# Order of the three attention score banks across the tensor, vector and scalar engines

A Trainium2 kernel in raw Bass, reviewed for correctness before it was run.

## The reference

~~~python
import numpy as np
import jax
import jax.numpy as jnp
def _softmax(x, axis=-1):
    return jax.nn.softmax(x, axis=axis)
def _gelu(x):
    return jax.nn.gelu(x, approximate=True)
def _silu(x):
    return jax.nn.silu(x)
def _sigmoid(x):
    return jax.nn.sigmoid(x)
def _layernorm(x, axis=-1, eps=1e-05):
    m = jnp.mean(x, axis=axis, keepdims=True)
    v = jnp.var(x, axis=axis, keepdims=True)
    return (x - m) / jnp.sqrt(v + eps)
def _scatter_add(tgt, idx, src, axis=0):
    return tgt.at[idx].add(src)
def _segment_sum(src, seg, n):
    return jax.ops.segment_sum(src, seg, n)
kernel_name = 'mk_xattn_ffn_d1_seqx_r2_861f9f'
def setup_inputs(seed: int=0):
    np.random.seed(seed)
    _w = jnp.asarray
    def _rec_inputs():
        import jax
        import jax.numpy as jnp
        _rk = jax.random.key(seed)
        x = 7.22e-05 + 1 * jax.random.normal(jax.random.fold_in(_rk, 1), (2, 2048, 512), jnp.float32)
        _lenS = 2048 - jax.random.randint(jax.random.fold_in(_rk, 7), (2,), 0, max(1, 2048 // 4) + 1, jnp.int32)
        _lenS2 = 77 - jax.random.randint(jax.random.fold_in(_rk, 8), (2,), 0, max(1, 77 // 4) + 1, jnp.int32)
        _ctx_1024P = jax.random.normal(jax.random.fold_in(_rk, 11), (2, 16, 512), jnp.float32)
        _ctx_1024c = jax.random.dirichlet(jax.random.fold_in(_rk, 511), 0.3 * jnp.ones((16,), jnp.float32), (2, 77))
        _ctx_1024t = jnp.einsum('bsk,bkd->bsd', _ctx_1024c, _ctx_1024P)
        _ctx_1024t = _ctx_1024t * jax.lax.rsqrt(jnp.mean(jnp.square(_ctx_1024t)) + 1e-12) * 0.953939
        ctx_1024 = 4.13588e-05 + 0.999923 * (_ctx_1024t + 0.3 * jax.random.normal(jax.random.fold_in(_rk, 611), (2, 77, 512), jnp.float32))
        return (x, ctx_1024)
    x, ctx_1024 = _rec_inputs()
    def _L0_xattn_setup():
        import jax, jax.numpy as jnp
        import numpy as np
        EMBED_DIM = 512
        NUM_HEADS = 16
        HEAD_DIM = EMBED_DIM // NUM_HEADS
        key = jax.random.key(seed)
        ks = jax.random.split(key, 11)
        s = 1.0 / np.sqrt(EMBED_DIM)
        inp = {'query': jax.random.normal(ks[0], (4, 1024, EMBED_DIM), jnp.float32), 'key': jax.random.normal(ks[1], (4, 1024, EMBED_DIM), jnp.float32), 'value': jax.random.normal(ks[2], (4, 1024, EMBED_DIM), jnp.float32), 'Wq': jax.random.uniform(ks[3], (EMBED_DIM, EMBED_DIM), jnp.float32, -s, s), 'bq': jax.random.uniform(ks[4], (EMBED_DIM,), jnp.float32, -s, s), 'Wk': jax.random.uniform(ks[5], (EMBED_DIM, EMBED_DIM), jnp.float32, -s, s), 'bk': jax.random.uniform(ks[6], (EMBED_DIM,), jnp.float32, -s, s), 'Wv': jax.random.uniform(ks[7], (EMBED_DIM, EMBED_DIM), jnp.float32, -s, s), 'bv': jax.random.uniform(ks[8], (EMBED_DIM,), jnp.float32, -s, s), 'Wo': jax.random.uniform(ks[9], (EMBED_DIM, EMBED_DIM), jnp.float32, -s, s), 'bo': jax.random.uniform(ks[10], (EMBED_DIM,), jnp.float32, -s, s)}
        return inp
    _L0_xattn_all = _L0_xattn_setup()
    _L0_xattn_in = {k: v for k, v in _L0_xattn_all.items() if k in ('Wq', 'bq', 'Wk', 'bk', 'Wv', 'bv', 'Wo', 'bo')}
    del _L0_xattn_all
    def _L0_ffn_setup():
        import jax, jax.numpy as jnp
        import numpy as np
        BLOCK = 16
        _GRID = jnp.array([0.0, 0.5, 1.0, 1.5, 2.0, 3.0, 4.0, 6.0], dtype=jnp.float32)
        _MID = jnp.array([0.25, 0.75, 1.25, 1.75, 2.5, 3.5, 5.0], dtype=jnp.float32)
        def fp4_quant_dequant(x):
            shape = x.shape
            xb = x.reshape(shape[:-1] + (shape[-1] // BLOCK, BLOCK))
            scale = jnp.max(jnp.abs(xb), axis=-1, keepdims=True) / 6.0
            scale = jnp.maximum(scale, jnp.float32(1e-12))
            xn = xb / scale
            idx = jnp.searchsorted(_MID, jnp.abs(xn))
            q = _GRID[idx] * jnp.sign(xn) * scale
            return q.reshape(shape)
        def fp4_linear(x, w):
            xq = fp4_quant_dequant(x)
            wq = fp4_quant_dequant(w)
            return jnp.einsum('bsk,nk->bsn', xq, wq)
        key = jax.random.key(seed)
        k1, k2, k3, k4 = jax.random.split(key, 4)
        H, I = (512, 1408)
        x = jax.random.normal(k1, (4, 2048, H), dtype=jnp.float32)
        w_gate = jax.random.normal(k2, (I, H), dtype=jnp.float32) * 0.02
        w_up = jax.random.normal(k3, (I, H), dtype=jnp.float32) * 0.02
        w_down = jax.random.normal(k4, (H, I), dtype=jnp.float32) * 0.02
        return {'x': x, 'w_gate': w_gate, 'w_up': w_up, 'w_down': w_down}
    _L0_ffn_all = _L0_ffn_setup()
    _L0_ffn_in = {k: v for k, v in _L0_ffn_all.items() if k in ('w_gate', 'w_up', 'w_down')}
    del _L0_ffn_all
    return {'x': x, 'ctx_1024': ctx_1024, 'L0_xattn_Wq': _L0_xattn_in['Wq'], 'L0_xattn_bq': _L0_xattn_in['bq'], 'L0_xattn_Wk': _L0_xattn_in['Wk'], 'L0_xattn_bk': _L0_xattn_in['bk'], 'L0_xattn_Wv': _L0_xattn_in['Wv'], 'L0_xattn_bv': _L0_xattn_in['bv'], 'L0_xattn_Wo': _L0_xattn_in['Wo'], 'L0_xattn_bo': _L0_xattn_in['bo'], 'L0_ffn_w_gate': _L0_ffn_in['w_gate'], 'L0_ffn_w_up': _L0_ffn_in['w_up'], 'L0_ffn_w_down': _L0_ffn_in['w_down']}
def reference(x, ctx_1024, L0_xattn_Wq, L0_xattn_bq, L0_xattn_Wk, L0_xattn_bk, L0_xattn_Wv, L0_xattn_bv, L0_xattn_Wo, L0_xattn_bo, L0_ffn_w_gate, L0_ffn_w_up, L0_ffn_w_down):
    import jax
    import jax.numpy as jnp
    def _L0_xattn_ref(query, key, value, Wq, bq, Wk, bk, Wv, bv, Wo, bo):
        import jax, jax.numpy as jnp
        import numpy as np
        EMBED_DIM = 512
        NUM_HEADS = 16
        HEAD_DIM = EMBED_DIM // NUM_HEADS
        B, T, E = query.shape
        S = key.shape[1]
        H, D = (NUM_HEADS, HEAD_DIM)
        q = (query @ Wq.T + bq).reshape(B, T, H, D).transpose(0, 2, 1, 3)
        k = (key @ Wk.T + bk).reshape(B, S, H, D).transpose(0, 2, 1, 3)
        v = (value @ Wv.T + bv).reshape(B, S, H, D).transpose(0, 2, 1, 3)
        scores = jnp.einsum('bhtd,bhsd->bhts', q, k) / np.sqrt(D)
        causal = jnp.triu(jnp.full((T, S), -jnp.inf, jnp.float32), k=1)
        scores = scores + causal[None, None]
        attn = jax.nn.softmax(scores, axis=-1)
        out = jnp.einsum('bhts,bhsd->bhtd', attn, v)
        out = out.transpose(0, 2, 1, 3).reshape(B, T, E)
        out = out @ Wo.T + bo
        return out
    def _L0_ffn_ref(x, w_gate, w_up, w_down):
        import jax, jax.numpy as jnp
        import numpy as np
        BLOCK = 16
        _GRID = jnp.array([0.0, 0.5, 1.0, 1.5, 2.0, 3.0, 4.0, 6.0], dtype=jnp.float32)
        _MID = jnp.array([0.25, 0.75, 1.25, 1.75, 2.5, 3.5, 5.0], dtype=jnp.float32)
        def fp4_quant_dequant(x):
            shape = x.shape
            xb = x.reshape(shape[:-1] + (shape[-1] // BLOCK, BLOCK))
            scale = jnp.max(jnp.abs(xb), axis=-1, keepdims=True) / 6.0
            scale = jnp.maximum(scale, jnp.float32(1e-12))
            xn = xb / scale
            idx = jnp.searchsorted(_MID, jnp.abs(xn))
            q = _GRID[idx] * jnp.sign(xn) * scale
            return q.reshape(shape)
        def fp4_linear(x, w):
            xq = fp4_quant_dequant(x)
            wq = fp4_quant_dequant(w)
            return jnp.einsum('bsk,nk->bsn', xq, wq)
        gate = fp4_linear(x, w_gate)
        y = fp4_linear(x, w_up)
        h = jax.nn.silu(gate) * y
        return fp4_linear(h, w_down)
    x = x + _L0_xattn_ref(_layernorm(x, axis=-1), ctx_1024, ctx_1024, L0_xattn_Wq, L0_xattn_bq, L0_xattn_Wk, L0_xattn_bk, L0_xattn_Wv, L0_xattn_bv, L0_xattn_Wo, L0_xattn_bo)
    x = x + _L0_ffn_ref(_layernorm(x, axis=-1), L0_ffn_w_gate, L0_ffn_w_up, L0_ffn_w_down)
    return x
_drawn_inputs = setup_inputs
def setup_inputs(seed=0):
    import zlib
    import numpy as np
    out = dict(_drawn_inputs(seed))
    spreads = {}
    factors = {'L0_xattn_bq': 39.22, 'L0_xattn_bk': 64.0, 'L0_xattn_bv': 3.344}
    for name, (base, spread) in spreads.items():
        noise = np.random.default_rng([zlib.crc32(name.encode()), seed]).standard_normal(out[name].shape)
        drawn = base * np.exp(spread * noise) if base else spread * noise
        out[name] = jnp.asarray(drawn.astype(out[name].dtype))
    for name, factor in factors.items():
        out[name] = (out[name] * factor).astype(out[name].dtype)
    return out
~~~

## The kernel before

This version passed the check below.

Parts that the change does not touch are left out, as marked.

~~~python
from collections import namedtuple
from contextlib import ExitStack
import numpy as np
import concourse.bass as bass
from concourse import mybir
F32 = mybir.dt.float32
F32R = mybir.dt.float32r
BF16 = mybir.dt.bfloat16
I16 = mybir.dt.int16
ACT = mybir.ActivationFunctionType
ALU = mybir.AluOpType
AX = mybir.AxisListType
P = 128
B, SEQ, E = 2, 2048, 512
CTX = 77
HEADS, HD = 16, 32
FF = 1408
EC = E // P
FC = FF // P
T = B * SEQ // P
TB = SEQ // P
SCALE = float(HD) ** -0.5
LN_EPS = 1e-5
MASKED = -1.0e30
S_BANKS = 3
S_HEADS = 6
PAIR = 2 * CTX
S_ORDER = [[4 * c + 2 * r + j for c in range(3) for j in range(2)] for r in range(2)] + [[12, 13, 14, 15]]
HALF_HEADS = HEADS // 2
HALF_ROWS = HALF_HEADS * CTX
PV_CHUNKS = -(-HALF_ROWS // P)
VW = HD + 1
def pv_chunk(k):
    lo, hi = k * P, min((k + 1) * P, HALF_ROWS)
    return hi - lo, lo // CTX, (hi - 1) // CTX
PLACED = sum(pv_chunk(k)[2] - pv_chunk(k)[1] + 1 for k in range(PV_CHUNKS))
PV_HEADS = max(pv_chunk(k)[2] - pv_chunk(k)[1] + 1 for k in range(PV_CHUNKS))
BLK = 16
QMAX = 6.0
TINY = 1e-12
TIES_DOWN = 1.0 - 2.0 ** -23
EXP_MASK = 0x7F80
HALF_BIT = 0x0040
ULP_SHIFT = 2.0 ** 22
ULP_FLOOR = 1.5 * ULP_SHIFT
RING = 5
GU_N = 352
GU = FF // GU_N
HQ_GROUPS = [(0, 4), (4, 8), (8, FC)]
SC = FC + EC
SB = SC * P // BLK
def valid(t):
    return not isinstance(t, int) or 0 <= t < T
def reached(value):
    return not isinstance(value, int) or value > 0
def bcast(ap, n):
    return ap.unsqueeze(2).to_broadcast([ap.shape[0], ap.shape[1], n])
def blocks(ap):
    return ap.rearrange("p (b k) -> p b k", k=BLK)
class Part:
    def __init__(self, lo=None, hi=None):
        self.cols = slice(lo, hi)
        self.blocks = slice(lo and lo // BLK, hi and hi // BLK)
ALL = Part()
class Quant:
    def __init__(self, ctx, nc, name, n):
        nb = n // BLK
        sb = lambda s, shape, dt=F32: ctx.enter_context(nc.sbuf_tensor(f"{name}_{s}", shape, dt))
        sem = lambda s: ctx.enter_context(nc.semaphore(f"{name}_{s}"))
        self.amax, self.scale = sb("amax", [P, nb]), sb("scale", [P, nb])
        self.inv, self.ninv = sb("inv", [P, nb]), sb("ninv", [P, nb])
        self.z, self.magic = sb("z", [P, n]), sb("magic", [P, n], BF16)
        self.amax_ready, self.scale_ready = sem("amax_ready"), sem("scale_ready")
        self.inv_ready, self.ninv_ready = sem("inv_ready"), sem("ninv_ready")
        self.z_ready, self.shifted_ready = sem("z_ready"), sem("shifted_ready")
        self.magic_ready, self.sum_ready, self.grid_ready = sem("magic_ready"), sem("sum_ready"), sem("grid_ready")
    def block_max(self, v, src, part=ALL):
        v.tensor_reduce(self.amax[:, part.blocks], blocks(src[:, part.cols]), AX.X, ALU.max,
                        apply_absolute_value=True).then_inc(self.amax_ready, 1)
    def block_scale(self, v, done, factor=1.0 / QMAX, part=ALL):
        v.wait_ge(self.amax_ready, done)
        v.tensor_scalar(self.scale[:, part.blocks], self.amax[:, part.blocks], factor, TINY,
                        ALU.mult, ALU.max).then_inc(self.scale_ready, 1)
    def invert(self, v, done, part=ALL):
        v.wait_ge(self.scale_ready, done)
        v.reciprocal(self.inv[:, part.blocks], self.scale[:, part.blocks]).then_inc(self.inv_ready, 1)
    def negate(self, v, done, factor=1.0, part=ALL):
        v.wait_ge(self.inv_ready, done)
        v.tensor_scalar(self.ninv[:, part.blocks], self.inv[:, part.blocks], factor, -TIES_DOWN,
                        ALU.mult, ALU.mult).then_inc(self.ninv_ready, 1)
    def divide(self, v, done, src, part=ALL):
        v.wait_ge(self.ninv_ready, done)
# ... lines 93 to 113 left out
def split_matmuls(pe, out, pairs, rhs_slice=None):
    n = len(pairs)
    last = None
    for i, (lh, ll, rh, rl) in enumerate(pairs):
        pe.matmul(out, lh, rh, start=(i == 0), stop=False)
        pe.matmul(out, lh, rl, start=False, stop=False)
        last = pe.matmul(out, ll, rh, start=False, stop=(i == n - 1))
    return last
ROW = 2 * FF
KEPT = 3 * P
ROOM = ROW - KEPT
class Setup:
    def __init__(self, nc):
        with ExitStack() as sctx:
            def row(*tiles):
                sctx.enter_context(nc.sbuf_tensor(f"kept_{tiles[0][0]}", [P, KEPT], F32))
                made = [sctx.enter_context(nc.sbuf_tensor(name, shape, F32)) for name, shape in tiles]
                used = sum(int(np.prod(shape[1:])) for _, shape in tiles)
                sctx.enter_context(nc.sbuf_tensor(f"left_{tiles[0][0]}", [P, ROOM - used], F32))
                return made
            self.w_nat = [row((f"w_nat{i}", [P, EC, E]))[0] for i in range(4)]
            self.wkt, self.wvt = row(("wkt", [P, EC, E]))[0], row(("wvt", [P, EC, E]))[0]
            self.cin, self.ctxT = row(("cin", [CTX, B, E]), ("ctxT", [P, EC, B, CTX]))
            self.bv_all, self.bias_nat = row(("bv_all", [CTX, E]), ("bias_nat", [EC, 2, P]))
class Shared:
    def __init__(self, ctx, nc):
        sb = lambda name, shape, dt=F32: ctx.enter_context(nc.sbuf_tensor(name, shape, dt))
# ... lines 141 to 150 left out
        self.xn_ps = ctx.enter_context(nc.psum_tensor("xn_ps", [P, 512], F32))
        self.x1_stored, self.wd_stored = ctx.enter_context(nc.semaphore("x1_stored")), ctx.enter_context(nc.semaphore("wd_stored"))
GU_PIECES = 2 * FC
PIECES = GU_PIECES + FC
BY_DMA = 3
class FfnInput:
    def __init__(self, ctx, nc, k):
        sb = lambda name, shape: ctx.enter_context(nc.sbuf_tensor(name, shape, F32))
        sem = lambda name: ctx.enter_context(nc.semaphore(name))
# ... lines 160 to 232 left out
def attention(nc, keep, k, f, x, ctx_in, Wq, bq, Wk, bk, Wv, bv, Wo, bo, w_gate, w_up, w_down, x1_dram, wd_dram, ws_dram):
    with ExitStack() as ctx:
        sb = lambda name, shape, dt=F32: ctx.enter_context(nc.sbuf_tensor(name, shape, dt))
        ps = lambda name, shape: ctx.enter_context(nc.psum_tensor(name, shape, F32))
        sem = lambda name: keep.enter_context(nc.semaphore(name))
        TP = 3
        ident = k.ident
        ident16 = sb("ident16", [P, P], BF16)
        mask = sb("mask", [P, CTX], BF16)
        vext = sb("vext", [CTX, B, 2, HALF_HEADS, VW])
        wqh, wql = sb("wqh", [P, EC, E], F32R), sb("wql", [P, EC, E], F32R)
        bqc = sb("bqc", [P, EC])
        bkc = sb("bkc", [P, EC])
        bo_all = sb("bo_all", [P, E])
        kbd = sb("kbd", [P, B, EC, 4 * CTX])
        vbd = sb("vbd", [P, B, 2, PV_CHUNKS, PV_HEADS * VW])
        xin, xn, xnh, xnl, w_q, wquant, xn_ps = k.xin, k.xn, k.xnh, k.xnl, k.w_q, k.quant, k.xn_ps
# ... lines 250 to 261 left out
        with ExitStack() as sctx:
            sps = lambda name, shape, dt=F32: sctx.enter_context(nc.psum_tensor(name, shape, dt))
# ... lines 264 to 267 left out
        q = sb("q", [P, E])
        qt = sb("qt", [P, EC, P])
        nsmax = sb("nsmax", [P, HEADS])
        probs = sb("probs", [P, HEADS * CTX])
        probsT = sb("probsT", [P, 2 * PV_CHUNKS, P])
        rsum = sb("rsum", [P, HEADS])
# ... lines 274 to 278 left out
        q_ps = ps("q_ps", [P, 512])
        s_ps = ps("s_ps", [P, S_BANKS, 512])
        o_ps = ps("o_ps", [P, 2, 512])
        w_ps = ps("w_ps", [P, 512])
# ... lines 283 to 294 left out
        q_done, q_copied, qT_done, q_ready = sem("q_done"), sem("q_copied"), sem("qT_done"), sem("q_ready")
        s_done, nsmax_ready, probs_ready = (sem(n) for n in ("s_done", "nsmax_ready", "probs_ready"))
        pT_done, pT_ready = sem("pT_done"), sem("pT_ready")
        pv_done, rsum_ready, att_ready = sem("pv_done"), sem("rsum_ready"), sem("att_ready")
# ... lines 299 to 304 left out
        LAST = T + 1
        LOOPS = [(4, TB), (TB + 1, GU_PIECES - 2), (GU_PIECES, T - 2)]
# ... lines 307 to 320 left out
        def sp_part(sp):
# ... lines 322 to 371 left out
            sp.dma_start(cin[:], ctx_in.rearrange("b s d -> s b d")).then_inc(in_loaded, 16)
            for i, row in enumerate((bq, bk)):
                sp.dma_start(bias_nat[:, i, :], row.rearrange("(c p) -> c p", p=P)).then_inc(in_loaded, 16)
            load(0)
# ... lines 376 to 389 left out
            for b in range(B):
                sp.wait_ge(v_ready, b + 1)
                for c in range(PV_CHUNKS):
                    rows, h0, h1 = pv_chunk(c)
                    for h in range(h0, h1 + 1):
                        lo, hi = max(h * CTX, c * P), min((h + 1) * CTX, c * P + rows)
                        sp.dma_start(vbd[lo - c * P:hi - c * P, b, :, c, (h - h0) * VW:(h - h0 + 1) * VW],
                                     vext[lo - h * CTX:hi - h * CTX, b, :, h, :]).then_inc(v_placed[b], 16)
            for a in range(1, T + 2):
                n, t = a + 2, a - 2
# ... lines 400 to 414 left out
        def pool_part(pool):
# ... lines 416 to 454 left out
            pool.affine_select(out=mask[:], in_=mask[:], compare_op=ALU.is_ge, fill=MASKED, base=0,
                               pattern=[[-1, CTX]], channel_multiplier=1).then_inc(const_ready, 1)
            pool.memset(k.half_neg[:], -0.5).then_inc(const_ready, 1)
            pool.memset(k.eps[:], LN_EPS).then_inc(pool_consts, 1)
            pool.memset(k.minus_one[:], -1.0).then_inc(pool_consts, 1)
            pool.memset(k.over_qmax[:], 1.0 / QMAX).then_inc(pool_consts, 1)
            pool.memset(vext[:, :, :, :, HD:VW], 1.0).then_inc(const_ready, 1)
            pool.memset(kbd[:], 0.0).then_inc(zeroed, 1)
            pool.memset(vbd[:], 0.0).then_inc(zeroed, 1)
            pool.wait_ge(const_ready, 3)
# ... lines 465 to 481 left out
        def pe_part(pe, first_gate, first_up):
# ... lines 483 to 497 left out
            def biases():
                pe.wait_ge(in_loaded, 16 * 3)
                for b in range(B):
                    for c in range(EC):
                        pe.transpose(kp[:, b, c * P:c * P + CTX], cin[:, b, c * P:(c + 1) * P], ident[0:CTX, 0:CTX])
                for i in range(2):
                    last = pe.transpose(s_ps[:, 2, 8 * i:8 * i + EC], bias_nat[:, i, :], ident[0:EC, 0:EC])
                last.then_inc(small_done, 1)
            def keys():
                pe.wait_ge(small_ready, 3)
                pe.wait_ge(wth_ready, EC)
                for c in range(EC):
                    out = kp[:, c // 2, (c % 2) * 256:(c % 2) * 256 + B * CTX]
                    for d in range(EC):
                        last = pe.matmul(out, wkt[:, d, c * P:(c + 1) * P],
# ... lines 513 to 515 left out
            def values(b):
                pe.wait_ge(wth_ready, 3 * EC)
                for d in range(EC):
                    last = pe.matmul(o_ps[0:CTX, b, :], ctxT[:, d, b, :], wvt[:, d, :], start=(d == 0), stop=(d == EC - 1))
                last.then_inc(v_done, 1)
            def project_q(a):
# ... lines 522 to 525 left out
                else:
                    pe.wait_ge(wth_ready, 2 * EC)
                    pe.wait_ge(wtl_ready, EC)
                split_matmuls(pe, q_ps[:], [(xnh[:, d, :], xnl[:, d, :], wqh[:, d, :], wql[:, d, :])
                                            for d in range(EC)]).then_inc(q_done, 1)
            def transpose_q(a):
                pe.wait_ge(q_copied, a + 1)
                for c in range(EC):
                    last = pe.transpose(q_ps[:, c * P:(c + 1) * P], q[:, c * P:(c + 1) * P], ident[:])
                last.then_inc(qT_done, 1)
            def transpose_piece(n):
                pe.wait_ge(wq_ready, n + 1)
                pe.wait_ge(xnl_ready, (1, 2, 2)[n])
                if n == 2:
                    pe.wait_ge(wl_ready, 2)
                for c in range(4):
                    last = pe.transpose(xn_ps[:, c * P:(c + 1) * P], w_q[:, c * P:(c + 1) * P], ident[:])
                last.then_inc(wT_done, 1)
            def transpose_scales(n):
                pe.wait_ge(wquant.scale_ready, n + 1)
                pe.wait_ge(xnl_ready, min(n, T) if isinstance(n, int) else n)
                pe.transpose(xn_ps[0:E // BLK, 0:P], wquant.scale[:], ident[:]).then_inc(w_rows_done, 1)
            def transpose_att(t):
                pe.wait_ge(att_ready, 2 * (t + 1))
                if reached(t):
                    pe.wait_ge(x1_ready, t)
                for c in range(EC):
                    last = pe.transpose(w_ps[:, c * P:(c + 1) * P], att[:, c * P:(c + 1) * P], ident[:])
                last.then_inc(atT_done, 1)
            def transpose_probs(t):
                pe.wait_ge(probs_ready, S_BANKS * (t + 1))
                for i in range(2 * PV_CHUNKS):
                    half, c = divmod(i, PV_CHUNKS)
                    rows = pv_chunk(c)[0]
                    at = half * HALF_ROWS + c * P
                    last = pe.transpose(s_ps[0:rows, i // 4, (i % 4) * P:(i % 4 + 1) * P], probs[:, at:at + rows], ident[:])
                    if i % 4 == 3 or i == 2 * PV_CHUNKS - 1:
                        last.then_inc(pT_done, 1)
            def transpose_xn(t):
                pe.wait_ge(xn_ready, t + 1)
                if isinstance(t, int) and 1 <= t <= 2:
                    pe.wait_ge(wl_ready, 2 * t - 1)
                elif reached(t):
                    pe.wait_ge(w_rows_ready, t - BY_DMA + 1)
                for c in range(EC):
                    last = pe.transpose(xn_ps[:, c * P:(c + 1) * P], xn[:, c * P:(c + 1) * P], ident[:])
                last.then_inc(xnT_done, 1)
            def project_out(t):
                pe.wait_ge(ath_ready, t + 1)
                pe.wait_ge(atl_ready, t + 1)
                split_matmuls(pe, w_ps[:], [(ath[:, c, :], atl[:, c, :], woh[:, c, :], wol[:, c, :])
                                            for c in range(EC)]).then_inc(wo_done, 1)
            def scores(a):
                pe.wait_ge(q_ready, a + 1)
                if reached(a):
                    pe.wait_ge(pT_ready, S_BANKS * a)
                if not reached(a):
                    pe.wait_ge(kbd_ready, 1)
                b = a // TB
                causal = isinstance(a, int) and a % TB == 0
                def masked(out, heads):
                    if causal:
                        pe.matmul(out, ident16[:], mask[:].unsqueeze(1).to_broadcast([P, heads, CTX]), start=True, stop=False)
                for c in range(3):
                    pairs = [s_ps[:, half, c * PAIR:(c + 1) * PAIR] for half in range(2)]
                    for half in range(2):
                        masked(pairs[half], 2)
                    for half in range(2):
                        r = slice(64 * half, 64 * (half + 1))
                        last = pe.matmul(pairs[half], qt[r, c, :], kbd[r, b, c, half * PAIR:(half + 1) * PAIR],
                                         start=not causal, stop=True)
                        if c == 2:
                            last.then_inc(s_done, 1)
                masked(s_ps[:, 2, 0:4 * CTX], 4)
                pe.matmul(s_ps[:, 2, 0:4 * CTX], qt[:, 3, :], kbd[:, b, 3, :],
                          start=not causal, stop=True).then_inc(s_done, 1)
            def probs_v(t):
                pe.wait_ge(pT_ready, S_BANKS * (t + 1))
                if reached(t):
                    pe.wait_ge(att_ready, 2 * t)
                b = t // TB
                if not reached(t):
                    pe.wait_ge(v_placed[0], 16 * PLACED)
                    pe.wait_ge(wth_ready, 4 * EC)
                    pe.wait_ge(wtl_ready, 2 * EC)
                elif isinstance(t, int) and t == 1:
                    pe.wait_ge(v_placed[1], 16 * PLACED)
                for half in range(2):
                    for c in range(PV_CHUNKS):
                        rows, h0, h1 = pv_chunk(c)
                        i = half * PV_CHUNKS + c
                        last = pe.matmul(o_ps[:, half, h0 * VW:(h1 + 1) * VW], probsT[0:rows, i, :],
                                         vbd[0:rows, b, half, c, 0:(h1 - h0 + 1) * VW],
                                         start=(c == 0), stop=(c == PV_CHUNKS - 1), skip_group_check=True)
                    last.then_inc(pv_done, 1)
            def iteration(a, n, down=None):
                if valid(a):
                    project_q(a)
                if isinstance(a, int) and a == 1:
                    transpose_piece(2)
                if valid(a - 2):
                    transpose_att(a - 2)
                if valid(a - 1):
                    transpose_probs(a - 1)
                if valid(a):
                    transpose_q(a)
                if valid(a + 1):
                    transpose_xn(a + 1)
                if isinstance(a, int) and a == T:
                    first_gate(pe, 0)
                if isinstance(a, int) and a == T + 1:
                    first_gate(pe, 1)
                if valid(a - 2):
                    project_out(a - 2)
                if valid(a):
                    scores(a)
                if valid(a - 1):
                    probs_v(a - 1)
                if isinstance(a, int) and a == T:
                    first_up(pe)
                if by_dma(n):
                    transpose_scales(n)
                if first_input(a, 0):
                    pe.wait_ge(w_rows_ready, PIECES - BY_DMA)
                    pe.wait_ge(xnl_ready, T)
                    f.transpose(pe, 0)
            pe.wait_ge(ident_ready, 1)
            weight_transposed(0)
            biases()
            weight_transposed(1)
            transpose_xn(0)
            keys()
            project_q(0)
            weight_transposed(2)
            transpose_q(0)
            values(0)
            transpose_piece(0)
            scores(0)
            transpose_xn(1)
            values(1)
            transpose_piece(1)
            weight_transposed(3)
            run(pe, iteration, 1)
        def act_part(act):
            def att_high(t):
                act.wait_ge(atT_done, t + 1)
                if reached(t):
                    act.wait_ge(wo_done, t)
                act.activation(ath[:].rearrange("p c k -> p (c k)"), w_ps[:], ACT.Copy).then_inc(ath_ready, 1)
            def q_copy(t):
                act.wait_ge(q_done, t + 1)
                if reached(t):
                    act.wait_ge(qT_done, t)
                act.activation(q[:], q_ps[:], ACT.Copy).then_inc(q_copied, 1)
            def piece_high(n, down):
                if by_dma(n):
                    act.wait_ge(wq_ready, n + 1)
                else:
                    act.wait_ge(wT_done, n + 1)
                if down:
                    c = n - GU_PIECES
                    if isinstance(c, int) and c >= 2:
                        act.wait_ge(wd_stored, 16 * (c - 1))
                    if not isinstance(c, int):
                        act.wait_ge(wd_stored, 16 * (c - 1))
                    dst = wd_out[:, c % 2, 0, :].rearrange("p (c k) -> p c k", k=P)
                else:
                    dst = k.wguh[:, :, bass.ds(n * P, P)]
                src = w_q if by_dma(n) else xn_ps
                act.activation(dst, src[:].rearrange("p (c k) -> p c k", k=P), ACT.Copy).then_inc(wh_ready, 1)
            def scale_rows(n):
                act.wait_ge(w_rows_done, n - BY_DMA + 1)
                if not isinstance(n, int) or n > BY_DMA:
                    act.wait_ge(w_rows_stored, 16 * (n - BY_DMA))
                act.activation(w_rows[:], xn_ps[0:E // BLK, 0:P], ACT.Copy).then_inc(w_rows_ready, 1)
            def probs_copy(t):
                if reached(t):
                    act.wait_ge(pv_done, 2 * t)
                for bank in range(S_BANKS):
                    n0, n1 = 4 * bank, min(4 * bank + 4, 2 * PV_CHUNKS)
                    act.wait_ge(pT_done, S_BANKS * t + bank + 1)
                    act.activation(probsT[:, n0:n1, :].rearrange("p c k -> p (c k)"), s_ps[:, bank, 0:(n1 - n0) * P],
                                   ACT.Copy).then_inc(pT_ready, 1)
            def xn_high(t):
                act.wait_ge(xnT_done, t + 1)
                if reached(t):
                    act.wait_ge(q_done, t)
                act.activation(xnh[:].rearrange("p c k -> p (c k)"), xn_ps[:], ACT.Copy).then_inc(xnh_ready, 1)
            def exps(t):
                if reached(t):
                    act.wait_ge(pT_done, S_BANKS * t)
                for bank in range(S_BANKS):
                    act.wait_ge(nsmax_ready, S_BANKS * t + bank + 1)
                    for i, h in enumerate(S_ORDER[bank]):
                        at = bank * S_HEADS + i
                        last = act.activation(probs[:, h * CTX:(h + 1) * CTX], s_ps[:, bank, i * CTX:(i + 1) * CTX], ACT.Exp,
                                              bias=nsmax[:, at:at + 1], scale=1.0)
                    last.then_inc(probs_ready, 1)
            def iteration(a, n, down=None):
                down = n - 1 >= GU_PIECES if isinstance(n, int) else down
                if first_input(a, 0):
                    act.wait_ge(xnT_done, T)
                    f.centre(act, 0)
                if first_input(a, 1):
                    f.centre(act, 1)
                if first_input(a, 2):
                    f.centre(act, 2)
                if valid(a):
                    q_copy(a)
                if valid(a - 2):
                    att_high(a - 2)
                if valid(a - 1):
                    probs_copy(a - 1)
                if piece(n):
                    if not isinstance(n, int) or n > BY_DMA:
                        act.wait_ge(grid_t_loaded, 16 * (n - BY_DMA))
                    wquant.shift(act, n + 1)
                if first_input(a, 0):
                    act.wait_ge(grid_t_loaded, 16 * (PIECES - BY_DMA))
                if first_input(a, 0, 1, 2):
                    wquant.shift(act, PIECES + a - T + 2)
                if valid(a + 1):
                    xn_high(a + 1)
                if valid(a):
                    exps(a)
                if by_dma(n - 1):
                    piece_high(n - 1, down)
                if by_dma(n):
                    scale_rows(n)
                if first_input(a, 0):
                    act.wait_ge(q_done, T)
                    f.high(act, 0)
            def weight_high(i):
                for n in range(i * EC, (i + 1) * EC):
                    act.wait_ge(wt_done, n + 1)
                    act.activation((wkt, wqh, wvt, woh)[i][:, n % EC, :], tp[:, n % TP, :], ACT.Copy).then_inc(wth_ready, 1)
            weight_high(0)
            weight_high(1)
            xn_high(0)
            wquant.shift(act, 1)
            q_copy(0)
            weight_high(2)
            piece_high(0, False)
            wquant.shift(act, 2)
            xn_high(1)
            exps(0)
            piece_high(1, False)
            weight_high(3)
            wquant.shift(act, 3)
            piece_high(2, False)
            run(act, iteration, 1)
        def dve_part(dve):
            def att_low(t):
                dve.wait_ge(ath_ready, t + 1)
                if reached(t):
                    dve.wait_ge(wo_done, t)
                dve.tensor_tensor(atl[:].rearrange("p c k -> p (c k)"), w_ps[:],
                                  ath[:].rearrange("p c k -> p (c k)").bitcast(F32), ALU.subtract).then_inc(atl_ready, 1)
            def q_bias(t):
                dve.wait_ge(qT_done, t + 1)
                if reached(t):
                    dve.wait_ge(s_done, S_BANKS * t)
                dve.tensor_tensor(qt[:], q_ps[:].rearrange("p (c k) -> p c k", k=P), bcast(bqc[:], P), ALU.add).then_inc(q_ready, 1)
            def xn_low(t):
                dve.wait_ge(xnh_ready, t + 1)
                dve.tensor_tensor(xnl[:].rearrange("p c k -> p (c k)"), xn_ps[:],
                                  xnh[:].rearrange("p c k -> p (c k)").bitcast(F32), ALU.subtract).then_inc(xnl_ready, 1)
            def residual(t):
                dve.wait_ge(wo_done, t + 1)
                dve.wait_ge(xb_ready, t + 1)
                if reached(t - 1):
                    dve.wait_ge(x1_stored, 16 * (t - 1))
                dve.tensor_tensor(x1[:, t % 2, :], w_ps[:], xin[:, t % RING, :], ALU.add).then_inc(x1_ready, 1)
            def score_max(t):
                if reached(t):
                    dve.wait_ge(probs_ready, S_BANKS * t)
                for bank in range(S_BANKS):
                    h0, h1 = bank * S_HEADS, min((bank + 1) * S_HEADS, HEADS)
                    dve.wait_ge(s_done, S_BANKS * t + bank + 1)
                    dve.tensor_reduce(nsmax[:, h0:h1],
                                      s_ps[:, bank, 0:(h1 - h0) * CTX].rearrange("p (h s) -> p h s", s=CTX),
                                      AX.X, ALU.max, negate=True).then_inc(nsmax_ready, 1)
            def normalise_att(t):
                if reached(t):
                    dve.wait_ge(atT_done, t)
                for half in range(2):
                    heads = slice(half * HALF_HEADS, (half + 1) * HALF_HEADS)
                    o = o_ps[:, half, 0:HALF_HEADS * VW].rearrange("p (h w) -> p h w", w=VW)
                    dve.wait_ge(pv_done, 2 * t + half + 1)
                    dve.reciprocal(rsum[:, heads].unsqueeze(2), o[:, :, HD:VW]).then_inc(rsum_ready, 1)
                    dve.wait_ge(rsum_ready, 2 * t + half + 1)
                    dve.tensor_tensor(att[:, half * 256:(half + 1) * 256].rearrange("p (h d) -> p h d", d=HD),
                                      o[:, :, 0:HD], bcast(rsum[:, heads], HD), ALU.mult).then_inc(att_ready, 1)
            def norm_stats(t):
                dve.wait_ge(x_loaded, 16 * (t + 1))
                dve.bn_stats(stats[:], xin[:, t % RING, :]).then_inc(stats_ready, 1)
                dve.wait_ge(stats_ready, 1)
                dve.wait_ge(stats_ready, t + 1)
                dve.bn_aggr(mv[:], stats[:]).then_inc(mv_ready, 1)
            def norm_apply(t):
                dve.wait_ge(rstd_ready, t + 1)
                if reached(t):
                    dve.wait_ge(xnT_done, t)
                dve.tensor_scalar(xn[:], xin[:, t % RING, :], mv[:, 0:1], rstd[:, 0:1],
                                  ALU.subtract, ALU.mult).then_inc(xn_ready, 1)
            def piece_low(n, down):
                dve.wait_ge(wh_ready, n + 1)
                if down:
                    c = n - GU_PIECES
                    high, low = (wd_out[:, c % 2, i, :].rearrange("p (c k) -> p c k", k=P) for i in range(2))
                else:
                    high, low = (w[:, :, bass.ds(n * P, P)] for w in (k.wguh, k.wgul))
                src = w_q if by_dma(n) else xn_ps
                dve.tensor_tensor(low, src[:].rearrange("p (c k) -> p c k", k=P), high.bitcast(F32),
                                  ALU.subtract).then_inc(wl_ready, 1)
            def grid_values(n):
                dve.wait_ge(wquant.sum_ready, n + 1)
                dve.scalar_tensor_tensor(out=wquant.magic[:], in0=wquant.magic[:], scalar=ULP_FLOOR, in1=wquant.z[:],
                                         op0=ALU.max, op1=ALU.subtract).then_inc(wquant.grid_ready, 1)
            def iteration(a, n, down=None):
                down = n - 2 >= GU_PIECES if isinstance(n, int) else down
                w = w_in[:, n % 2, :]
                u = a - T + 1
                if piece(n):
                    dve.wait_ge(piece_loaded, 16 * (n + 1))
                    wquant.block_max(dve, w)
                if first_input(a, 0, 1, 2):
                    f.block_max(dve, u)
                if valid(a - 2):
                    att_low(a - 2)
                if first_input(a, 0):
                    dve.wait_ge(w_rows_done, PIECES - BY_DMA)
                if first_input(a, 0, 1, 2):
                    f.invert(dve, u)
                    if u == 1:
                        dve.wait_ge(f.xqT_done, 1)
                    f.divide(dve, u)
                if piece(n):
                    if not isinstance(n, int) or n > BY_DMA:
                        dve.wait_ge(w_rows_done, n - BY_DMA)
                    wquant.block_scale(dve, n + 1)
                    wquant.invert(dve, n + 1)
# ... lines 868 to 902 left out
            def biases():
                dve.wait_ge(small_done, 1)
                dve.tensor_copy(ctxT[:].rearrange("p c b s -> p b c s"),
                                kp[:].rearrange("p b (c s) -> p b c s", s=P)[:, :, :, 0:CTX]).then_inc(small_ready, 1)
                dve.tensor_copy(bqc[:], s_ps[:, 2, 0:EC]).then_inc(small_ready, 1)
                dve.tensor_scalar(bkc[:], s_ps[:, 2, 8:8 + EC], SCALE, None, ALU.mult).then_inc(small_ready, 1)
            def keys():
                dve.wait_ge(k_done, 1)
                dve.wait_ge(zeroed, 1)
                dve.wait_ge(small_ready, 3)
                for b in range(B):
                    for i in range(4):
                        r = slice(i * HD, (i + 1) * HD)
                        last = dve.scalar_tensor_tensor(
                            out=kbd[r, b, :, i * CTX:(i + 1) * CTX],
                            in0=kp[r].rearrange("p a (c s) -> p (a c) s", c=2)[:, :, b * CTX:(b + 1) * CTX],
                            scalar=SCALE, in1=bcast(bkc[r, :], CTX), op0=ALU.mult, op1=ALU.add)
                last.then_inc(kbd_ready, 1)
            def values(b):
# ... lines 922 to 924 left out
                dve.tensor_tensor(vext[:, b, :, :, 0:HD].rearrange("s a h d -> s (a h) d"),
                                  o_ps[0:CTX, b, :].rearrange("s (h d) -> s h d", d=HD),
                                  bv_all[:].rearrange("s (h d) -> s h d", d=HD), ALU.add).then_inc(v_ready, 1)
            def weight_low(i):
# ... lines 929 to 975 left out
def feed_forward(nc, keep, k, f, over, x1_dram, wd_dram, st_dram, out):
    with ExitStack() as ctx:
        sb = lambda name, shape, dt=F32: ctx.enter_context(nc.sbuf_tensor(name, shape, dt))
        sem = lambda name: keep.enter_context(nc.semaphore(name))
# ... lines 980 to 994 left out
        ps = lambda name, shape: ctx.enter_context(nc.psum_tensor(name, shape, F32))
# ... lines 996 to 1012 left out
        NG = len(HQ_GROUPS)
        END = T - 1
        lasth, lastl = (w[:, 0, 0:FF].rearrange("p (c k) -> p c k", k=P) for w in (k.wguh, k.wgul))
        FIRST_PART, LAST_PART = Part(None, 2 * GU_N), Part(2 * GU_N, None)
# ... lines 1017 to 1032 left out
        LOOP_FROM, LOOP_TO = 4, T - 2
        WD_PARTS = [(0, 6), (6, 9), (9, FC)]
        MID = HQ_GROUPS[1][1]
# ... lines 1036 to 1055 left out
        def first_gate(pe, c):
# ... lines 1057 to 1060 left out
            else:
                pe.wait_ge(over.probsT_taken, S_BANKS * T)
            cols = slice(c * GU_N, (c + 1) * GU_N)
            split_matmuls(pe, g_ps[:, c, 0:GU_N], [
# ... lines 1065 to 1134 left out
        def pe_part(pe):
# ... lines 1136 to 1172 left out
            def down(t, c0=0, c1=FC):
# ... lines 1174 to 1183 left out
                high, low, total = high_of(t), low_of(t), sum_of(t)
                for g, (first, end) in enumerate(HQ_GROUPS):
                    for c in range(max(first, c0), min(end, c1)):
                        if not reached(t) and c in [first_of for first_of, _ in WD_PARTS]:
# ... lines 1188 to 1445 left out
def program(nc, x, ctx_in, Wq, bq, Wk, bk, Wv, bv, Wo, bo, w_gate, w_up, w_down, out):
    x1_dram = nc.dram_tensor("x1_dram", (B * SEQ, E), F32, kind="Internal").ap()
    wd_dram = nc.dram_tensor("wd_dram", (P, 2, FC, E), F32, kind="Internal").ap()
    st_dram = nc.dram_tensor("st_dram", (P // BLK, SC * P), F32, kind="Internal").ap()
    ws_dram = nc.dram_tensor("ws_dram", (P // BLK, EC, P), F32, kind="Internal").ap()
# ... lines 1451 to 1477 left out
_INS = ['x', 'ctx_1024', 'L0_xattn_Wq', 'L0_xattn_bq', 'L0_xattn_Wk', 'L0_xattn_bk', 'L0_xattn_Wv', 'L0_xattn_bv',
        'L0_xattn_Wo', 'L0_xattn_bo', 'L0_ffn_w_gate', 'L0_ffn_w_up', 'L0_ffn_w_down']
def kernel(**inputs):
# ... lines 1481 to 1485 left out
    for name in _INS:
        a = _np.ascontiguousarray(inputs[name])
        arrays[f"in_{name}_dram"] = a
        args.append(nc.dram_tensor(f"in_{name}_dram", a.shape, mybir.dt.from_np(a.dtype), kind="ExternalInput").ap())
    args.append(nc.dram_tensor("out_0_dram", (B, SEQ, E), F32, kind="ExternalOutput").ap())
# ... lines 1491 to 1494 left out
~~~

## The change

The scores of the sixteen heads sit in three PSUM banks, and bank 2 needs one full-height matmul where banks 0 and 1 need three half-height matmuls each. The change issues bank 2 first, so that its row maximum can start on the vector engine while the tensor engine still fills the other two banks. A list `S_DONE = [2, 0, 1]` records the order in which the banks finish. `score_max` and `exps` walk the banks in that order, so the three stages form a pipeline with less waiting.

~~~diff
--- before.py
+++ after.py
@@ -25,8 +25,9 @@
 S_BANKS = 3
 S_HEADS = 6
 PAIR = 2 * CTX
 S_ORDER = [[4 * c + 2 * r + j for c in range(3) for j in range(2)] for r in range(2)] + [[12, 13, 14, 15]]
+S_DONE = [2, 0, 1]
 HALF_HEADS = HEADS // 2
 HALF_ROWS = HALF_HEADS * CTX
 PV_CHUNKS = -(-HALF_ROWS // P)
 VW = HD + 1
@@ -585,8 +586,11 @@
                 causal = isinstance(a, int) and a % TB == 0
                 def masked(out, heads):
                     if causal:
                         pe.matmul(out, ident16[:], mask[:].unsqueeze(1).to_broadcast([P, heads, CTX]), start=True, stop=False)
+                masked(s_ps[:, 2, 0:4 * CTX], 4)
+                pe.matmul(s_ps[:, 2, 0:4 * CTX], qt[:, 3, :], kbd[:, b, 3, :],
+                          start=not causal, stop=True).then_inc(s_done, 1)
                 for c in range(3):
                     pairs = [s_ps[:, half, c * PAIR:(c + 1) * PAIR] for half in range(2)]
                     for half in range(2):
                         masked(pairs[half], 2)
@@ -595,11 +599,8 @@
                         last = pe.matmul(pairs[half], qt[r, c, :], kbd[r, b, c, half * PAIR:(half + 1) * PAIR],
                                          start=not causal, stop=True)
                         if c == 2:
                             last.then_inc(s_done, 1)
-                masked(s_ps[:, 2, 0:4 * CTX], 4)
-                pe.matmul(s_ps[:, 2, 0:4 * CTX], qt[:, 3, :], kbd[:, b, 3, :],
-                          start=not causal, stop=True).then_inc(s_done, 1)
             def probs_v(t):
                 pe.wait_ge(pT_ready, S_BANKS * (t + 1))
                 if reached(t):
                     pe.wait_ge(att_ready, 2 * t)
@@ -713,10 +714,10 @@
                 act.activation(xnh[:].rearrange("p c k -> p (c k)"), xn_ps[:], ACT.Copy).then_inc(xnh_ready, 1)
             def exps(t):
                 if reached(t):
                     act.wait_ge(pT_done, S_BANKS * t)
-                for bank in range(S_BANKS):
-                    act.wait_ge(nsmax_ready, S_BANKS * t + bank + 1)
+                for n, bank in enumerate(S_DONE):
+                    act.wait_ge(nsmax_ready, S_BANKS * t + n + 1)
                     for i, h in enumerate(S_ORDER[bank]):
                         at = bank * S_HEADS + i
                         last = act.activation(probs[:, h * CTX:(h + 1) * CTX], s_ps[:, bank, i * CTX:(i + 1) * CTX], ACT.Exp,
                                               bias=nsmax[:, at:at + 1], scale=1.0)
@@ -798,11 +799,11 @@
                 dve.tensor_tensor(x1[:, t % 2, :], w_ps[:], xin[:, t % RING, :], ALU.add).then_inc(x1_ready, 1)
             def score_max(t):
                 if reached(t):
                     dve.wait_ge(probs_ready, S_BANKS * t)
-                for bank in range(S_BANKS):
+                for i, bank in enumerate(S_DONE):
                     h0, h1 = bank * S_HEADS, min((bank + 1) * S_HEADS, HEADS)
-                    dve.wait_ge(s_done, S_BANKS * t + bank + 1)
+                    dve.wait_ge(s_done, S_BANKS * t + i + 1)
                     dve.tensor_reduce(nsmax[:, h0:h1],
                                       s_ps[:, bank, 0:(h1 - h0) * CTX].rearrange("p (h s) -> p h s", s=CTX),
                                       AX.X, ALU.max, negate=True).then_inc(nsmax_ready, 1)
             def normalise_att(t):
~~~

## The check

The check is the build for the chip, then a run in the instruction-level simulator with its race detector on. The run must end, and the outputs must be finite and agree with the reference within bounds. The ways it can end:

A. it passes
B. a data race: two accesses to the same memory (SBUF, PSUM or DRAM) that nothing orders, a PSUM bank conflict among them
C. a semaphore race: a wait that different increments can meet, or an increment or clear that is not ordered with a wait and can change what the wait sees
D. deadlock or hang: instructions wait on each other for ever, whether the build finds the cycle, the simulator stops, or the run times out
E. NaN or inf turns up in an output or on the way
F. wrong values: finite, but they differ from the reference by more than the check allows
G. a read of memory that was never written or still holds another tile's data, or an access out of bounds
H. the build refuses the kernel: no space, an operand or instruction that the hardware rules do not allow, or a check of the builder such as low-precision accumulation
I. the chip stops the program with an error

## The review, before the run

The riskiest point is the meaning of the `s_done` counts. `scores(a)` still posts three increments per tile, now on the bank 2 matmul, on half 0 at `c == 2` (bank 0), and on half 1 at `c == 2` (bank 1). For tile t they take the count to 3t+1, 3t+2 and 3t+3. `score_max` pairs `dve.wait_ge(s_done, S_BANKS * t + i + 1)` with `S_DONE[i]`, so 3t+1 guards bank 2, 3t+2 bank 0 and 3t+3 bank 1. The order agrees. At t = 31 the last value is 96 on both sides.

`nsmax_ready` rises once per bank in the order 2, 0, 1. `exps` waits for `S_BANKS * t + n + 1` with `n` from `enumerate(S_DONE)`, so each wait matches the bank it reads. Columns stay tied to the bank number. `score_max` writes `h0 = bank * S_HEADS`, giving 12:16, 0:6 and 6:12, and `exps` reads `at = bank * S_HEADS + i`. `S_ORDER[2]` is heads 12 to 15 in both versions, and `probs` is still addressed by head. The new loop variables `n` and `i` shadow nothing used later.

The visible waits on `probs_ready` use only whole-tile totals: `S_BANKS * (t + 1)` in `transpose_probs` and `S_BANKS * t` in `score_max`. The changed bank order cannot satisfy either of them early.

Reuse of `s_ps`: every wait in `scores` stands before its first matmul (`q_ready`, `pT_ready` at 3a, and `kbd_ready` on the first tile). Moving bank 2 ahead of banks 0 and 1 therefore skips no wait. `probs_copy` has drained all three banks of the previous tile by then. The next writer, `transpose_probs`, waits for every exponential of this tile.

Bank 2 in setup: `biases()` puts the bias transposes in `s_ps[:, 2, ...]`. The vector engine reads them before `small_ready` reaches 3. Tensor engine `keys()` waits for that count, and `kbd_ready` comes later still. Scratch banks `kp` and `tp` probably share PSUM with the main tensors. Any ordering `kp` relied on was established before the first score matmul, and it still is; `tp` is not touched by the change.

Bank conflicts: the vector engine reads bank 2 while the tensor engine writes banks 0 and 1, then reads bank 0 while bank 1 finishes. The scalar engine reads a bank only after its maximum is complete. No two engines share a bank in these windows.

Accumulation: on causal tiles `masked(s_ps[:, 2, 0:4 * CTX], 4)` still opens the group immediately before the matmul that closes it. Banks 0 and 1 keep their sequence. Clearing written bits applies to one bank, so bank 2 is untouched by the later `start=True` matmuls. This agrees with the zero-region rule in the Trainium skill's "PSUM — Partial Sum Buffer".

Reuse of `qt`: `q_bias` waits for `s_done` at 3t. The last increment now sits on a 64-row matmul instead of the full one. The bank 2 matmul and the last half 0 matmul each carry their own increment, so reaching the total requires all of them. The Trainium skill's "TensorE: Matmul & The Clock Gate" also says matmuls complete in program order.

Deadlock: no wait or increment was added or dropped, and each engine's order of stages is unchanged. The producer and both consumers still go through the same counts in the same order as before, so no wait can circle back.

Reads and shapes: bank 2 writes 4 × 77 = 308 columns and the reduction reads 308. Banks 0 and 1 write 3 × 154 = 462 columns and the reduction reads 6 × 77 = 462. Nothing unwritten is read. The arithmetic per head is identical, so the values cannot move.

The place that deserves the least trust is code not shown that might wait on a partial count of `s_done`, `nsmax_ready` or `probs_ready`, such as `first_gate`, `first_up` or `weight_transposed(3)`. The one handoff visible there is `over.probsT_taken` at `S_BANKS * T`, which is a total and is independent of the order within a tile.

Chances: A 95%, B 1.5%, C 0.5%, D 0.8%, E 0.2%, F 0.8%, G 0.4%, H 0.6%, I 0.2%.

Forecast: A

## The result

The version passed the check. It also gave the right result on a Trainium2 chip.

## An earlier try

An earlier version of this change failed with a data race:

~~~text
PsumBankConflict: PSUM bank conflict (core 0): PE WRITE(s_ps) and the earlier PE WRITE(s_ps) both use PSUM bank 4, partitions 0-31, and nothing orders them: the earlier instruction is PE instruction #114 and engine PE is only synchronized with PE instructions through #94. PSUM collision: two Tensor Engine matmuls from different row tiles (stationary operands at SBUF partitions 0 and 64, tiling mode 64x128) write the same PSUM bank quadrant (partitions 0-127 and 0-127) without ordering. The PE array runs different row tiles of one tiling mode concurrently; on trn2 this is NRT error 1004 (PSUM_COLLISION) at 4 or more fp32 columns per matmul and silently wrong sums at 1-2 columns. Order the two with a semaphore wait, or put them on different banks. (neuron-cc's scheduler fences such pairs, in a pass concourse does not run; Tile serializes the accesses to each PSUM bank.)
Prior Instruction I-2242 :  PE Matmult out=[dt.float32@s_ps_set+1024:[[1536, 128], [1, 154]]] in=[dt.float32@kbd_set+924:[[2464, 64], [1, 154]], dt.float32@qt_set+384:[[512, 64], [1, 128]]] start_tensor_calc=False stop_tensor_calc=True tile_size=(64, 128) tile_position=(0, 0) 
[cut]
~~~

From that version to this one:

~~~diff
--- before.py
+++ after.py
@@ -19,21 +19,20 @@
 FC = FF // P
 T = B * SEQ // P
 TB = SEQ // P
 SCALE = float(HD) ** -0.5
 LN_EPS = 1e-5
 MASKED = -1.0e30
 S_BANKS = 3
 S_HEADS = 6
 PAIR = 2 * CTX
-S_PAIRS = [(0, 1), (0, 0), (1, 1), (1, 0), (2, 1), (3, 0), (2, 0), (3, 1)]
 S_ORDER = [[4 * c + 2 * r + j for c in range(3) for j in range(2)] for r in range(2)] + [[12, 13, 14, 15]]
-S_DONE = [1, 0, 2]
+S_DONE = [2, 0, 1]
 HALF_HEADS = HEADS // 2
 HALF_ROWS = HALF_HEADS * CTX
 PV_CHUNKS = -(-HALF_ROWS // P)
 VW = HD + 1
 def pv_chunk(k):
     lo, hi = k * P, min((k + 1) * P, HALF_ROWS)
     return hi - lo, lo // CTX, (hi - 1) // CTX
 PLACED = sum(pv_chunk(k)[2] - pv_chunk(k)[1] + 1 for k in range(PV_CHUNKS))
 PV_HEADS = max(pv_chunk(k)[2] - pv_chunk(k)[1] + 1 for k in range(PV_CHUNKS))
@@ -579,27 +578,34 @@
                                             for c in range(EC)]).then_inc(wo_done, 1)
             def scores(a):
                 pe.wait_ge(q_ready, a + 1)
                 if reached(a):
                     pe.wait_ge(pT_ready, S_BANKS * a)
                 if not reached(a):
                     pe.wait_ge(kbd_ready, 1)
                 b = a // TB
                 causal = isinstance(a, int) and a % TB == 0
-                for c, half in S_PAIRS:
-                    bank, at = (half, c * PAIR) if c < 3 else (2, half * PAIR)
-                    out, r = s_ps[:, bank, at:at + PAIR], slice(64 * half, 64 * (half + 1))
+                def masked(out, heads):
                     if causal:
-                        pe.matmul(out, ident16[:], mask[:].unsqueeze(1).to_broadcast([P, 2, CTX]), start=True, stop=False)
-                    last = pe.matmul(out, qt[r, c, :], kbd[r, b, c, half * PAIR:(half + 1) * PAIR],
-                                     start=not causal, stop=True)
-                    if (c, half) in ((2, 1), (2, 0), (3, 1)):
-                        last.then_inc(s_done, 1)
+                        pe.matmul(out, ident16[:], mask[:].unsqueeze(1).to_broadcast([P, heads, CTX]), start=True, stop=False)
+                masked(s_ps[:, 2, 0:4 * CTX], 4)
+                pe.matmul(s_ps[:, 2, 0:4 * CTX], qt[:, 3, :], kbd[:, b, 3, :],
+                          start=not causal, stop=True).then_inc(s_done, 1)
+                for c in range(3):
+                    pairs = [s_ps[:, half, c * PAIR:(c + 1) * PAIR] for half in range(2)]
+                    for half in range(2):
+                        masked(pairs[half], 2)
+                    for half in range(2):
+                        r = slice(64 * half, 64 * (half + 1))
+                        last = pe.matmul(pairs[half], qt[r, c, :], kbd[r, b, c, half * PAIR:(half + 1) * PAIR],
+                                         start=not causal, stop=True)
+                        if c == 2:
+                            last.then_inc(s_done, 1)
             def probs_v(t):
                 pe.wait_ge(pT_ready, S_BANKS * (t + 1))
                 if reached(t):
                     pe.wait_ge(att_ready, 2 * t)
                 b = t // TB
                 if not reached(t):
                     pe.wait_ge(v_placed[0], 16 * PLACED)
                     pe.wait_ge(wth_ready, 4 * EC)
                     pe.wait_ge(wtl_ready, 2 * EC)
~~~

## Which parts matter

Each of these was run through the same check:

- the change without its part at lines 589 to 589 (from `for c in range(3):`) of the kernel before: read memory that it had not written, or went out of bounds ("RuntimeError: Attempt to read data for psum tensor s_ps (id: 7) accessed memory that's partially uninitialized")
- the change without its part at lines 599 to 601 (from `masked(s_ps[:, 2, 0:4 * CTX], 4)`) of the kernel before: failed with a data race ("PsumBankConflict: PSUM bank conflict (core 0): DVE READ(s_ps) and the earlier PE WRITE(s_ps) both use PSUM bank 4, partitions 0-31, and nothing orders them: the earlier instruction is PE instruction #118 and engine DVE is only synchronized with PE instructions through #104. Two engines may not access one 2048-byte PSUM bank within the same 32-partition quadrant at the same time, reads included and whether or not their bytes overlap (here partitions 0-127 on PE and 0-127 on DVE): the bank is one single-ported RAM per partition and the hardware does not ar")
- the change without its part at lines 717 to 718 (from `for bank in range(S_BANKS):`) of the kernel before: read memory that it had not written, or went out of bounds ("RuntimeError: Attempt to read data for sbuf tensor nsmax (id: 76) accessed memory that's uninitialized")

## Why

Three engines must agree on one order of banks, and the risk is that a count is met by the wrong bank. In `scores(a)` the three `s_done` increments of a tile now come from the bank 2 matmul, then from half 0 and half 1 at `if c == 2:`. Counts 3t+1, 3t+2 and 3t+3 therefore mean banks 2, 0 and 1, which is `S_DONE = [2, 0, 1]`.

`score_max` waits for `S_BANKS * t + i + 1` with `i` from `enumerate(S_DONE)`. It then posts `nsmax_ready` in that same order. `exps` waits for `S_BANKS * t + n + 1` over the same list. Columns and heads stay indexed by `bank`, so only the order of the work moves.

**`exps` left in the old order.** Its first wait asks for `nsmax_ready` at 1. Bank 2's maximum meets it, but the code then reads `nsmax[:, 0:6]` for bank 0. That run reported "RuntimeError: Attempt to read data for sbuf tensor nsmax (id: 76) accessed memory that's uninitialized". Only tile 0 can show it in this form, since `nsmax` is written from then on.

**The new bank 2 matmul left out.** Two increments per tile remain. Count 1 is then bank 0's, and `score_max` reads bank 2, which no score matmul has filled. The run reported `s_ps` as "partially uninitialized".

**The old bank 2 matmul kept as well.** Bank 2 is scored twice. Count 1 releases the vector engine into bank 2 while the second write is still to come. The message names PE #118, with the vector engine synchronized only through #104.

On a causal tile, twelve matmuls follow the first bank 2 matmul (three passes of two masks and two scores). The second mask and the second matmul come after them, which makes a gap of 14. Counting the setup with 16 transposes per `weight_transposed` (its body is left out) puts the first bank 2 matmul of `scores(0)` at #104. The race is thus the tile 0 maximum against the repeated write.

**Row tiles on the tensor engine.** The earlier try filled bank 2 with two 64-row matmuls, `(3, 0)` and `(3, 1)`, from SBUF partitions 0 and 64. It failed with a PE against PE conflict on PSUM bank 4. The prior output there, `s_ps_set+1024`, is 1024 fp32 columns in, hence bank 2 of `s_ps`.

This version issues one full-height matmul, `qt[:, 3, :]` against `kbd[:, b, 3, :]`. In the other two banks, row tile `half` writes only `pairs[half]`, so partitions 0–63 feed bank 0 and partitions 64–127 feed bank 1. No bank receives both row tiles.

**Reuse of bank 2.** It used to be scored last and is now scored first, although `probs_copy` drains it last. `pe.wait_ge(pT_ready, S_BANKS * a)` still stands before every score matmul from tile 1 on and is a whole-tile total, so all three copies have finished. A wait for only part of that total would have left bank 2 unprotected (not run). `transpose_probs`, `q_bias` and the first wait of `score_max` also use totals, which a permutation inside the tile does not alter.

**Not settled.** `score_max` left alone in the old order was not run. By the code it would read bank 0 after only bank 2 was done. Nothing shown measures whether the new order is faster.

## On a chip

A simulator pass does not by itself show that the overlapping accesses to neighbouring score banks stay apart under real timing. By the Trainium skill's "PSUM — Partial Sum Buffer", the hardware neither arbitrates nor stalls on a collision; the run ends with status 1004, and near the edge of an overlap a read can be wrong even without that error. For this version the reported Trainium2 run gave the right result; its speed there is not shown.

## The review in hindsight

The forecast was right. The deciding step was matching counts to banks: "3t+1 guards bank 2, 3t+2 bank 0 and 3t+3 bank 1", followed through `nsmax_ready` into `exps`. The runs with a part left out fail where those pairings, or the single write of bank 2, are broken.

There is one real gap. Under bank conflicts the review concluded "No two engines share a bank in these windows" and looked only at pairs of engines. The tensor engine can collide with itself when matmuls from different row tiles write one bank, and the earlier try failed on exactly that. The lines that close this are `r = slice(64 * half, 64 * (half + 1))` with output `pairs[half]`, and the full-height `qt[:, 3, :]` for bank 2. The review should have quoted them as a safety argument; "full-height" stands only in the paragraph under The change, and the review mentions "the full one" only for the reuse of `qt`.

## What to carry to other kernels

When a producer's order changes under a counting semaphore, renumber every consumer that waits for a partial count, and check that each count names the buffer then read. A wait on a whole total keeps its meaning under a permutation inside that total, as long as every buffer still posts its own increment; check that it does. When a matmul moves, make sure the old copy is gone, because a second write after the signalled one can race with the reader. Check also that no PSUM bank quadrant receives unordered matmuls from two different row tiles of one tiling mode.
